# A change to a kernel

A Trainium2 kernel in raw Bass for eight cores. Each change is traced through the code before it is run; then its result is given, and at the end why.

## The inputs

From the reference program:

~~~python
kernel_name = 'mk_adj_preln_d4_adj_r2_ec4d1a'
~~~

The reference program's inputs, by name, type and shape, before any split over the cores:

~~~text
x: float32 [8, 1024, 128]
adj: int32 [8, 1024, 1024]
nodemask: float32 [8, 1024]
L0_gnn_weight: float32 [3, 128, 128]
L0_gnn_w_ih: float32 [384, 128]
L0_gnn_w_hh: float32 [384, 128]
L0_gnn_b_ih: float32 [384]
L0_gnn_b_hh: float32 [384]
L1_gnn_Wq: float32 [128, 128]
L1_gnn_Wk: float32 [128, 128]
L1_gnn_Wv: float32 [128, 128]
L1_gnn_Wo: float32 [128, 128]
L1_gnn_bo: float32 [128]
L2_gnn_W: float32 [128, 128]
L2_gnn_a: float32 [256, 1]
L3_gnn_W: float32 [128, 128]
L3_gnn_a: float32 [256, 1]
~~~

## The kernel

This version passes the check below. Parts that the changes do not touch are left out, as marked.

~~~python
from contextlib import ExitStack
from itertools import zip_longest
import concourse.bass as bass
from concourse import mybir
F32, BF16, F16, I32 = mybir.dt.float32, mybir.dt.bfloat16, mybir.dt.float16, mybir.dt.int32
ACT = mybir.ActivationFunctionType
ALU = mybir.AluOpType
P = 128
G, N, D = 8, 1024, 128
T = N // P
HALF = N // 2
TH = T // 2
LAYERS = 3
HEADS, HD = 8, 16
PAIRS = HEADS // 2
SLOT = 32
PARTS = 3
Q_BLOCKS = (0, 0, 1)
K_BLOCKS = (1, 0, 0)
ROWS = HD * len(Q_BLOCKS)
TOPS = 2
GROUP = P // 2
REST = HD * 2 * (PAIRS - 1)
TOP_UNIT = 64.0
LOW_TOP = -float(2 ** 21)
UNITS = 2 * PAIRS
ROW_BANKS, SCORE_BANKS = 3, 4
LAG = T // 2
UNIT_STEPS = T * PAIRS + LAG
AHEAD = 6
SLOPE = 0.2
EPS = 1e-5
NO_EDGE = -float(2 ** 100)
LOWEST = -3.0e38
LOW_F2 = -float(2 ** 70)
YBUFS, GBUFS = 8, 4
STEPS = 2 * T
RELUS_AHEAD = 4
TOP_AT = 5
NORM_FIRST = 3
WARM_START, WARM_SCORES, WARM_NORM, WARM_HALF = 21, 6, 20, 10
WARM_MAXIMA, WARM_ROWS = (7, 5), 4
WEXT = D + 3
PER_BANK = 3
STAGES = T
H_SCALE = float(2 ** 12)
PROBS = 16
OW = 132
GRU_COLS = {"ident": P, "wih_t": 3 * D, "w0_t": LAYERS * D, "whh_t": 3 * D, "bih": 3, "bhh": 3}
LATE_COLS = {"gat_wt": 2 * D, "gat_a": 4, "gat_arep": 4 * P, "wq": P + REST, "wk": P + REST, "wv": D, "wo": D,
             "wo_last": 2 * D, "bo": D, "slot_sum": P, "row_parts": 3}
def columns_of(tile, widths):
    at = 0
    for width in widths.values():
        yield tile[:, at:at + width]
        at += width
def build(nc, x, adj, adj_t, nodemask, gru_pack, late_pack, gat_w, out):
    with ExitStack() as ctx:
        def sb(name, shape, dt=F32):
            return ctx.enter_context(nc.sbuf_tensor(name, shape, dt))
        def sem(name):
            return ctx.enter_context(nc.semaphore(name))
        gru_s = sb("gru_s", [P, sum(GRU_COLS.values())])
        late_s = sb("late_s", [P, sum(LATE_COLS.values())])
        ident_s, wih_s, w0t_s, whh_s, bih_s, bhh_s = columns_of(gru_s, GRU_COLS)
        w0t_s = w0t_s.rearrange("p (l d) -> p l d", l=LAYERS)
        gwt_s, ga_s, garep_s, wq_s, wk_s, wv_s, wo_s, wo_last_s, bo_s, slotsum_s, rowparts_s = columns_of(late_s, LATE_COLS)
        gwt_s = gwt_s.rearrange("p (k d) -> p k d", k=2)
        ga_s = ga_s.rearrange("p (k c) -> p k c", k=2)
        garep_s = garep_s.rearrange("p (k c n) -> p k c n", k=2, c=2)
        wo_last_s = wo_last_s.rearrange("p (b d) -> p b d", b=2)
        brz_s = sb("brz_s", [P, 3])
        nbz_s = sb("nbz_s", [P, 1])
        gw_s = sb("gw_s", [P, 2, WEXT])
        warep_s = sb("warep_s", [P, 2, 2, P])
        identb_s = sb("identb_s", [P, P], BF16)
        minus_s = sb("minus_s", [PARTS, P], BF16)
        alone_col = sb("alone_col", [P, T], BF16)
        alone_row = sb("alone_row", [1, N], BF16)
        top_parts = sb("top_parts", [P, T, PARTS], BF16)
        top_row = sb("top_row", [PARTS, N], BF16)
        mask_s = sb("mask_s", [P, T])
        ones_s = sb("ones_s", [P, P])
        identh_s = sb("identh_s", [P, P], F16)
        minus_ident = sb("minus_ident", [P, P], F16)
        minus_lows = sb("minus_lows", [P, P], F16)
        ones_b = sb("ones_b", [P, PARTS], BF16)
        all_but_one = sb("all_but_one", [PARTS, 1])
        lone = sb("lone", [PARTS, N], BF16)
        top_units = sb("top_units", [TOPS, N], F16)
        rowsq = sb("rowsq", [P, 2])
        bound = sb("bound", [P, 2])
        grow = sb("grow", [P, 2])
        product = sb("product", [P, 1])
        shrink = sb("shrink", [P, 1])
        hsum = sb("hsum", [P, 2])
        vsum = sb("vsum", [1, HEADS, HD])
        vrest = sb("vrest", [1, HEADS, HD])
        vparts = sb("vparts", [1, PARTS, HEADS, SLOT], BF16)
        vsum_rows = sb("vsum_rows", [PARTS, HEADS, SLOT], BF16)
        edge01 = sb("edge01", [P, T, N], F16)
        noedge = sb("noedge", [P, T, N], BF16)
# ... lines 103 to 114 left out
        work = sb("work", [P, PROBS, HALF])
        q_rows = sb("q_rows", [P, PAIRS, N], F16)
        k_rows = sb("k_rows", [P, PAIRS, N], F16)
        qp = sb("qp", [P, 2, N], F16)
        kp = sb("kp", [P, 2, N], F16)
        vp = sb("vp", [P, T, HEADS, SLOT])
        rowmax = sb("rowmax", [P, 2, PAIRS, 2 * T])
        maxrest = sb("maxrest", [P, 2, 2 * TH])
        maxpart = sb("maxpart", [P, 2, 2 * TOPS * TH], F16)
# ... lines 124 to 134 left out
        psum = ctx.enter_context(nc.psum_tensor("banks", [P, 8, HALF], F32))
        halves = (slice(0, HALF), slice(HALF, N))
        quarters = (slice(0, HALF // 2), slice(HALF // 2, HALF))
        def two_banks(k):
            return psum[:, k:k + 2, :].rearrange("p a b -> p (a b)")
# ... lines 140 to 145 left out
        ctx_all = xn[:, :, :].rearrange("p t d -> p (t d)")
        squares = q_rows[:, PAIRS - 1, 0:4 * (P + REST)].bitcast(F32).rearrange("p (k c) -> p k c", k=2)
        f1row = qp[:, :, :].rearrange("p a n -> p (a n)").bitcast(F32)
        qmask_s, kmask_s, kunit_s = (rowparts_s[:, i:i + 1] for i in range(3))
# ... lines 150 to 154 left out
        WH_BANKS = len(wh_banks[0])
        f1_bank, f2_bank = (4, 7), (5, 6)
        last_sums, spread = 7, (4, 5, 6, 7)
        def score_bank(u):
            return (4, 7)[u % 2] if u < T else (4, 7, 5, 6)[u % 4]
        def sums(k, half):
            b = (bank_b, bank_a)[half][k][0]
            return psum[:, b:b + 2, 0:2 * OW].rearrange("p b (t c) -> p b t c", c=OW)
        gru_in, late_in = sem("gru_in"), sem("late_in")
        consts_ready, filled_s, folded, wfold_psum, wfold_ready = (
            sem(n) for n in ("consts_ready", "filled", "folded", "wfold_psum", "wfold_ready"))
        CONSTS, FILLS = 6, 14
        edge_ready, noedge_t_ready = sem("edge_ready"), sem("noedge_t_ready")
        x_in, stored = sem("x_in"), sem("stored")
        names = ("chain var_ready rstd_ready norm_ready turned hT_ready "
                 "hs_ready hnat_ready hi_ready lo_ready agg_ready aggT_ready hn_ready r_ready "
                 "n_ready z_ready rT_ready zT_ready wT_ready t_ready nT_ready h_ready back_ready "
                 "rowsq_ready sumsq_psum sumsq_saved bounded grow_ready product_ready shrink_ready weights_grown units_in "
                 "first_ready first_hi_ready rows0_ready proj_ready part1_ready rest_ready part2_ready rows_in maxpart_ready maxrow_ready rowmax_done "
                 "later_low later_rows hsum_ready crossed_in lone_psum lone_ready vsum_psum vsum_saved vsum_cut vsum_in "
                 "slot_ready slot_free v_psum v_ready score_ready prob_ready pv_done pair_saved "
                 "wh_psum wh_ready f2_ready f1_psum f1_ready fcol_saved alone_ready alone_psum alone_saved "
                 "small less_one top_ready top_psum toprow_ready gscore_ready relu_ready arg_ready gprob_ready "
                 "gpv_step gout_ready elu_out result_ready mask_in divided ctx_in rcp_ready spread_ready last_divided wo_ready gfold_ready").split()
        S = {n: sem(n) for n in names}
        stage_in = [sem(f"stage_in{k}") for k in range(STAGES)]
        stage_used = [sem(f"stage_used{k}") for k in range(STAGES)]
        max_in = [sem(f"max_in{u}") for u in range(UNITS)]
        def row_uses(unit):
            hp, half = divmod(unit, 2)
            return [("row", unit, hp, half * TH + i, a, h) for i in range(TH) for a in range(2) for h in range(2)]
        lead_uses = row_uses(0) + [("max", 0)] + row_uses(1)[:AHEAD]
        step_uses = row_uses(1)[AHEAD:]
        for unit in range(2, UNITS):
            rows = row_uses(unit)
            step_uses += rows[:2] + [("max", unit - 1)] + rows[2:]
        step_uses += [("max", UNITS - 1)] + [("sum", hp) for hp in range(PAIRS - 1)]
        slot_order = lead_uses + step_uses + [("sum", PAIRS - 1), ("wo",)]
        slot_at = {u: n for n, u in enumerate(slot_order)}
        def slot_bank(n):
            return n % ROW_BANKS
        def score_at(n):
            return ROW_BANKS + n % SCORE_BANKS
        def streams(step):
            at = [(half, *divmod(step - half * LAG, T)) for half in range(2)]
            return [(half, hp, kt) for half, hp, kt in at if step >= half * LAG and hp < PAIRS]
        jobs = [(step, half, hp, kt, a) for step in range(UNIT_STEPS) for a in (0, 1) for half, hp, kt in streams(step)]
        first_job = [sum(1 for j in jobs if j[0] < step) for step in range(UNIT_STEPS + 1)]
        def unit_ends(step):
            return [2 * hp + half for half, hp, kt in streams(step) if kt == T - 1]
        FIRST_ROWS = ((0, 0, 0), (1, 0, 2), (1, 1, 1))
        LATER_ROWS = 4
        rest_bank = ((3, 7), (5, 6))
        block = ctx.enter_context(nc.Block())
        gru_loads = [(gru_s[:], gru_pack)]
        late_loads = [(late_s[:], late_pack), (gw_s[:, :, 0:D], gat_w)]
        ROW_LOADS = 2 * (len(Q_BLOCKS) + len(K_BLOCKS))
        def rows_of(eng, keys, part):
            blocks, src, dst = ((Q_BLOCKS, qp, q_rows), (K_BLOCKS, kp, k_rows))[keys]
            eng.wait_ge(S[("part1_ready", "part2_ready")[part]], 2 * (keys + 1))
            for n, p in enumerate(blocks):
                if p == part:
                    for a in range(2):
                        eng.dma_start(dst[a * GROUP + n * HD:a * GROUP + (n + 1) * HD, 1:PAIRS, :],
                                      src[a * REST // 2:(a + 1) * REST // 2, part, :]).then_inc(S["rows_in"], 16)
        @block.sync
        def _(sp):
# ... lines 222 to 238 left out
            for a in range(2):
                for hp in range(1, PAIRS):
                    sp.dma_start(k_rows[a * GROUP + ROWS:a * GROUP + ROWS + TOPS, hp, :], top_units[:, :]).then_inc(S["units_in"], 16)
            def contexts(hp):
                sp.wait_ge(S["divided"], hp + 1)
                for j in range(4):
                    row = (2 * hp + j % 2) * HD
                    sp.dma_start(ctx_all[row:row + HD, halves[j // 2]], ctxn[SLOT * j:SLOT * j + HD, hp, :]).then_inc(S["ctx_in"], 16)
            def maxima_in(unit):
                hp, half = divmod(unit, 2)
                sp.wait_ge(S["maxrow_ready"], unit + 1)
                for a in range(2):
                    row = a * GROUP + ROWS
                    sp.dma_start(q_rows[row:row + TOPS, hp, halves[half]],
                                 maxrow[a * TOPS * TH:(a + 1) * TOPS * TH, unit % 2, :]).then_inc(max_in[unit], 16)
            for p in range(2):
                for keys in range(2):
# ... lines 256 to 258 left out
            sp.dma_start(vsum_rows[:, :, :], vparts[:, :, :, :]).then_inc(S["vsum_in"], 16)
            for unit in range(1, UNITS):
                maxima_in(unit)
            for hp in range(PAIRS - 1):
                contexts(hp)
            for h in range(2):
# ... lines 265 to 271 left out
            def deviations(*hs):
                for h in hs:
                    c = slice(h * TH, (h + 1) * TH)
                    norms[0] += 1
                    pool.wait_ge(S["var_ready"], norms[0])
                    pool.tensor_tensor(rstd[:, c], var[:, c], minus_half[:, c], ALU.pow).then_inc(S["rstd_ready"], 1)
# ... lines 278 to 324 left out
        def _(dve):
            v = nc.vector
            links = [0]
            def link(ins):
                links[0] += 1
                ins.then_inc(S["chain"], 1)
                dve.wait_ge(S["chain"], links[0])
            def chain():
                at = [0]
                def mark(ins):
                    links[0] += 1
                    ins.then_inc(S["chain"], 1)
                    at[0] = links[0]
                def before():
                    dve.wait_ge(S["chain"], at[0])
                return mark, before
            norms = [0]
            def normalise_steps(h, summed=False):
                ts = range(h * TH, (h + 1) * TH)
                c = slice(h * TH, (h + 1) * TH)
                mark, before = chain()
                if not summed:
                    for t in ts:
                        last = v.bn_stats(stats[:, t, :], xs[:, t, :])
                    mark(last)
                    yield
                    before()
                for t in ts:
                    last = v.bn_aggr(mv[:, t, :], stats[:, t, :])
                mark(last)
# ... lines 355 to 360 left out
                dve.wait_ge(S["rstd_ready"], n)
                for t in ts:
                    v.tensor_scalar(xn[:, t, :], xs[:, t, :], mv[:, t, 0:1], rstd[:, t:t + 1],
                                    ALU.subtract, ALU.mult).then_inc(S["norm_ready"], 1)
            def normalise(*hs, summed=False):
                for _ in zip_longest(*(normalise_steps(h, summed) for h in hs)):
                    pass
            def flat(tiles, h):
                return tiles[:, h * TH:(h + 1) * TH, :].rearrange("p t d -> p (t d)")
            dve.wait_ge(x_in, 16)
            normalise(0, 1)
            for h in range(2):
                dve.wait_ge(S["norm_ready"], TH * (h + 1))
                v.tensor_scalar(hs[:, halves[h]], flat(xn, h), 0.0, H_SCALE, ALU.max, ALU.mult).then_inc(S["hs_ready"], 1)
            dve.wait_ge(gru_in, 16 * len(gru_loads))
            v.tensor_tensor(brz_s[:], bih_s[:], bhh_s[:], ALU.add).then_inc(consts_ready, 1)
            dve.wait_ge(consts_ready, 1)
            v.tensor_scalar(nbz_s[:], brz_s[:, 1:2], -1.0, None, ALU.mult).then_inc(consts_ready, 1)
            for t in range(T):
                dve.wait_ge(stage_in[t], 16)
                v.tensor_scalar(edge01[:, t, :], stage[:, t, :], 0.0, None, ALU.not_equal).then_inc(edge_ready, 1)
                if t == 0:
                    for h in range(2):
                        dve.wait_ge(S["hi_ready"], h + 1)
                        v.tensor_tensor(h_lo[:, halves[h]], hs[:, halves[h]], h_hi[:, halves[h]], ALU.subtract
                                        ).then_inc(S["lo_ready"], 1)
            def no_edges(*ts):
                for t in ts:
                    v.tensor_scalar(noedge[:, t, :], stage[:, t, :], 0.0, NO_EDGE, ALU.is_le, ALU.mult
                                    ).then_inc(stage_used[t], 1)
# ... lines 391 to 394 left out
            for l in range(LAYERS):
# ... lines 396 to 401 left out
                if l == 1:
                    no_edges(*range(4, T))
                    dve.wait_ge(late_in, 16 * len(late_loads))
                    for keys in range(2):
                        v.tensor_tensor_reduce(squares[:, keys, :], w_rows[keys], w_rows[keys], 1.0, 0.0, ALU.mult, ALU.add,
# ... lines 407 to 430 left out
            for t in range(T):
                dve.wait_ge(stage_used[t], 1)
            def empty(use):
                n, kind = slot_at[use], use[0]
                bank = slot_bank(n)
                dve.wait_ge(S["slot_ready"], n + 1)
                if kind == "row":
                    _, unit, hp, t, a, h = use
                    if n >= 2:
                        dve.wait_ge(S["slot_free"], n - 1)
                    v.tensor_tensor_reduce(junk[:, n % 2, 0:HALF], psum[:, bank, :], noedge[:, t, halves[h]], 1.0, LOWEST,
                                           ALU.add, ALU.max, rowmax[:, h, hp, a * T + t:a * T + t + 1]
                                           ).then_inc(S["slot_free"], 1)
                elif kind == "max":
                    unit = use[1]
                    if unit >= 2:
                        dve.wait_ge(max_in[unit - 2], 16 * 2)
                    v.tensor_copy(maxrow[:, unit % 2, :], psum[0:2 * TOPS * TH, bank, :].bitcast(F16)[:, 0:P]
                                  ).then_inc(S["slot_free"], 1)
                    dve.wait_ge(S["slot_free"], n + 1)
                    dve.sem_inc(S["maxrow_ready"], 1)
                elif kind == "sum":
                    hp = use[1]
                    if hp:
                        dve.wait_ge(S["slot_free"], slot_at[("sum", hp - 1)] + 1)
                    link(v.reciprocal(rl[:], psum[:, bank, :]))
                    v.tensor_tensor(ctxn[:, hp, :], pvs[:, hp, :], rl[:], ALU.mult).then_inc(S["slot_free"], 1)
                    dve.wait_ge(S["slot_free"], n + 1)
                    dve.sem_inc(S["divided"], 1)
            def last_contexts():
                n = slot_at[("sum", PAIRS - 1)]
                hp = PAIRS - 1
                dve.wait_ge(S["slot_ready"], n + 1)
                link(v.reciprocal(rcp[:], psum[:, last_sums, 0:4 * TH]))
                v.tensor_copy(rl[:].rearrange("p (c r) -> p c r", r=SLOT), rcp[:, :, None].to_broadcast([P, 4 * TH, SLOT])
                              ).then_inc(S["rcp_ready"], 1)
                def divide(i):
                    c = slice(i * P, (i + 1) * P)
                    dve.wait_ge(S["spread_ready"], i + 1)
                    v.tensor_tensor(ctxn[:, hp, c], pvs[:, hp, c], psum[:, spread[i], 0:P], ALU.mult).then_inc(S["last_divided"], 1)
                def add(i):
                    dve.wait_ge(S["wo_ready"], i + 1)
                    x_i = xs[:, i:T:TH, :]
                    link(v.tensor_tensor(x_i, psum[:, i, 0:2 * P].rearrange("p (h d) -> p h d", h=2), x_i, ALU.add))
                    for t in (i, i + TH):
                        last = v.bn_stats(stats[:, t, :], xs[:, t, :])
                    return last
# ... lines 478 to 481 left out
                link(last)
            def cut_maxima(unit):
                hp, half = divmod(unit, 2)
                tops = [rowmax[:, h, hp, :].rearrange("p (a t) -> p a t", a=2)[:, :, half * TH:(half + 1) * TH] for h in range(2)]
                rest = maxrest[:, unit % 2, :].rearrange("p (a t) -> p a t", a=2)
                parts = maxpart[:, unit % 2, :].rearrange("p (a c t) -> p a c t", a=2, c=TOPS)
                dve.wait_ge(S["slot_free"], slot_at[("row", unit, hp, half * TH + TH - 1, 1, 1)] + 1)
                link(v.scalar_tensor_tensor(out=rest, in0=tops[0], scalar=LOW_TOP, in1=tops[1], op0=ALU.max, op1=ALU.max))
                link(v.tensor_scalar(parts[:, :, 0, :], rest, 1.0 / TOP_UNIT, None, ALU.mult))
                v.scalar_tensor_tensor(out=parts[:, :, 1, :], in0=parts[:, :, 0, :], scalar=-TOP_UNIT, in1=rest,
                                       op0=ALU.mult, op1=ALU.add).then_inc(S["maxpart_ready"], 1)
            dve.wait_ge(noedge_t_ready, T)
            for use in slot_order[:-2]:
                if use == ("max", 0):
                    cut_maxima(0)
                    dve.wait_ge(S["product_ready"], 1)
                    v.reciprocal(shrink[:], product[:]).then_inc(S["shrink_ready"], 1)
                empty(use)
                if use[0] == "row" and use[1] >= 1 and use[3:] == ((use[1] % 2) * TH + TH - 1, 1, 1):
                    cut_maxima(use[1])
            dve.wait_ge(S["slot_free"], slot_at[("row", 1, 0, T - 1, 1, 1)] + 1)
            link(v.tensor_tensor(gm[:], rowmax[:, 0, 0, 0:T], rowmax[:, 1, 0, 0:T], ALU.max))
            v.tensor_scalar(alone_col[:], gm[:], NO_EDGE / 2, NO_EDGE, ALU.is_lt, ALU.mult).then_inc(S["alone_ready"], 1)
            dve.wait_ge(late_in, 16 * len(late_loads))
            link(v.tensor_tensor(xs[:, :, :], xs[:, :, :], bo_s[:, None, :].to_broadcast([P, T, D]), ALU.add))
            last_contexts()
            normalise(0, 1, summed=True)
            for k in range(2):
                def row_maxima(t):
                    v.tensor_tensor_reduce(junk[:, t % 2, :], two_banks(f2_bank[0]), noedge[:, t, :], 1.0, LOW_F2,
                                           ALU.add, ALU.max, mf2[:, t:t + 1]).then_inc(S["rowmax_done"], 1)
# ... lines 513 to 526 left out
                def exponent(u):
                    dve.wait_ge(S["gscore_ready"], k * STEPS + u + 1)
                    dve.wait_ge(S["relu_ready"], k * STEPS + u + 1)
                    y = gy[:, u % YBUFS, :]
                    v.scalar_tensor_tensor(out=y, in0=psum[:, score_bank(u), :], scalar=fcol[:, u % T, 2:3], in1=y,
                                           op0=ALU.add, op1=ALU.add).then_inc(S["arg_ready"], 1)
# ... lines 533 to 598 left out
        def _(act):
            a = nc.scalar
            def turn_in(k, banks=(0, 1), hs=(0, 1)):
                for h in hs:
                    act.wait_ge(S["turned"], 2 * k + h + 1)
                    a.activation(hT[:, h * HALF:(h + 1) * HALF], psum[:, banks[h], :], ACT.Relu).then_inc(S["hT_ready"], 1)
# ... lines 605 to 612 left out
            for l in range(LAYERS):
# ... lines 614 to 617 left out
                for h in range(2):
# ... lines 619 to 624 left out
                    a.activation(zT[:, c], psum[:, 6 + h, :], ACT.Sigmoid, bias=brz_s[:, 1:2]).then_inc(S["zT_ready"], 1)
                    a.activation(wT[:, c], psum[:, 6 + h, :], ACT.Sigmoid, bias=nbz_s[:], scale=-1.0).then_inc(S["wT_ready"], 1)
                    act.wait_ge(S["t_ready"], 2 * l + h + 1)
                    a.activation(nT[:, c], tT[:, c], ACT.Tanh, bias=bih_s[:, 2:3]).then_inc(S["nT_ready"], 1)
# ... lines 629 to 647 left out
            def part(keys, h, p):
                out = (qp, kp)[keys][0:REST, p, halves[h]]
                act.wait_ge(S[("proj_ready", "rest_ready")[p]], 2 * keys + h + 1)
                a.copy(out, psum[0:REST, rest_bank[keys][h], :]).then_inc(S[("part1_ready", "part2_ready")[p]], 1)
            act.wait_ge(noedge_t_ready, T)
            for i, (keys, h, bank) in enumerate(FIRST_ROWS):
                act.wait_ge(S["first_ready"], i + 1)
                if keys:
                    a.activation(first_hi[:, i, :], psum[:, bank, :], ACT.Identity, bias=kunit_s).then_inc(S["first_hi_ready"], 1)
                else:
                    a.copy(first_hi[:, i, :], psum[:, bank, :]).then_inc(S["first_hi_ready"], 1)
            act.wait_ge(S["v_psum"], 2)
            a.copy(vp[:, :, :, 0:HD], two_banks(5).rearrange("p (t h d) -> p t h d", t=T, h=HEADS)).then_inc(S["v_ready"], 1)
            n = len(FIRST_ROWS)
            act.wait_ge(S["first_ready"], n + 1)
            a.copy(first_hi[:, n, :], psum[:, LATER_ROWS, :]).then_inc(S["first_hi_ready"], 1)
            part(0, 0, 0)
            act.wait_ge(S["later_low"], 1)
            a.copy(q_rows[:, 0, halves[1]], psum[:, LATER_ROWS, :]).then_inc(S["later_rows"], 1)
            part(0, 1, 0)
            for h in range(2):
                part(1, h, 0)
            for h in range(2):
                a.activation(workn[:, h, 0:HALF], hT[:, halves[h]], ACT.Copy, accum_out=hsum[:, h:h + 1]).then_inc(S["hsum_ready"], 1)
            for keys in range(2):
                for h in range(2):
                    part(keys, h, 1)
            act.wait_ge(S["vsum_psum"], 1)
            a.copy(vsum[:], psum[0:1, LATER_ROWS, 0:D].rearrange("p (h d) -> p h d", h=HEADS)).then_inc(S["vsum_saved"], 1)
            def save(unit):
                hp, half = divmod(unit, 2)
                rows = slice(half * GROUP, (half + 1) * GROUP)
                act.wait_ge(S["pv_done"], hp * T + half * LAG + T)
                a.copy(pvs[rows, hp, :], psum[rows, 7, :]).then_inc(S["pair_saved"], 1)
            act.wait_ge(S["shrink_ready"], 1)
            for n, (step, half, hp, kt, _) in enumerate(jobs):
                act.wait_ge(S["score_ready"], n + 1)
                if n >= PROBS:
                    act.wait_ge(S["pv_done"], jobs[n - PROBS][0] + 1)
                a.activation(work[:, n % PROBS, :], psum[:, score_at(n), :], ACT.Exp, scale=shrink[:]).then_inc(S["prob_ready"], 1)
                if step >= 2 and n == first_job[step] + 1:
                    for unit in unit_ends(step - 2):
                        save(unit)
            save(UNITS - 1)
            act.wait_ge(S["alone_psum"], 1)
            a.copy(alone_row[:], psum[0:1, 7, :].bitcast(BF16)).then_inc(S["alone_saved"], 1)
            for k in range(2):
                turn_in(2 + k, bank_a[k], (0, 1) if k == 0 else (1,))
                def projected(b):
                    tiles = slice(b * PER_BANK, min((b + 1) * PER_BANK, T))
                    n = tiles.stop - tiles.start
                    return tiles, psum[:, wh_banks[k][b], 0:n * WEXT].rearrange("p (t c) -> p t c", c=WEXT)
                def columns(b):
                    act.wait_ge(S["wh_psum"], WH_BANKS * k + b + 1)
                    tiles, o = projected(b)
                    a.copy(fcol[:, tiles, :], o[:, :, D:WEXT]).then_inc(S["fcol_saved"], 1)
                def states(b):
                    tiles, o = projected(b)
                    a.copy(wh[:, tiles, 0:D], o[:, :, 0:D]).then_inc(S["wh_ready"], 1)
                for h in range(2):
                    act.wait_ge(S["f1_psum"], 2 * k + h + 1)
                    a.copy(f1row[:, halves[h]], psum[:, f1_bank[h], :]).then_inc(S["f1_ready"], 1)
                def relu(u):
                    if u >= YBUFS:
                        act.wait_ge(S["gprob_ready"], k * STEPS + u - YBUFS + 1)
                    a.activation(gy[:, u % YBUFS, :], f1row[:, halves[u // T]], ACT.Relu, bias=fcol[:, u % T, 1:2]
                                 ).then_inc(S["relu_ready"], 1)
                def top_rows(half):
                    act.wait_ge(S["top_psum"], 2 * k + half + 1)
                    a.copy(top_row[:, halves[half]], psum[0:PARTS, bank_a[k][1], :].bitcast(BF16)[:, 0:HALF]
                           ).then_inc(S["toprow_ready"], 1)
                columns(0)
# ... lines 720 to 732 left out
                for u in range(STEPS):
                    act.wait_ge(S["arg_ready"], k * STEPS + u + 1)
                    if u >= GBUFS:
                        act.wait_ge(S["gpv_step"], k * STEPS + u - GBUFS + 1)
                    a.activation(gp[:, u % GBUFS, :], gy[:, u % YBUFS, :], ACT.Exp).then_inc(S["gprob_ready"], 1)
                    if u == TOP_AT:
                        top_rows(1)
                    if u + RELUS_AHEAD < STEPS:
                        relu(u + RELUS_AHEAD)
                    if k == 0 and u == T + 5:
                        act.wait_ge(S["gout_ready"], 1)
                        a.activation(gexp[:, 0, :], gup[:, 0, :], ACT.Exp).then_inc(S["elu_out"], 1)
                if k == 0:
                    turn_in(3, bank_a[1], (0,))
                    act.wait_ge(S["gout_ready"], 2)
                    a.activation(gexp[:, 1, :], gup[:, 1, :], ACT.Exp).then_inc(S["elu_out"], 1)
        @block.tensor
        def _(pe):
            mm = nc.tensor.matmul
            def keep_warm(n, bank, source=edge01[:, 0, :]):
                for _ in range(n):
                    mm(psum[:, bank, :], source[:, 0:P], source[:, 0:HALF], start=True, stop=True)
            def turn_out(k, banks=(0, 1), hs=(0, 1)):
                for h in hs:
                    for t in range(TH):
                        pe.wait_ge(S["norm_ready"], k * T + h * TH + t + 1)
                        last = nc.tensor.transpose(psum[:, banks[h], t * P:(t + 1) * P], xn[:, h * TH + t, :], ident_s[:])
                    last.then_inc(S["turned"], 1)
            pe.wait_ge(filled_s, 1)
            keep_warm(WARM_START, 2, qp[:, 0, :])
            pe.wait_ge(gru_in, 16 * len(gru_loads))
            for l in range(LAYERS):
                last = mm(psum[:, 4 + l, 0:3 * D], w0t_s[:, l, :], wih_s[:], start=True, stop=True)
            last.then_inc(wfold_psum, 1)
            turn_out(0)
            def tiles_of(h):
                return range(h * TH, (h + 1) * TH)
            def natural(l, h):
                pe.wait_ge(S["h_ready"], 2 * (l - 1) + h + 1)
                for t in range(TH):
                    last = nc.tensor.transpose(psum[:, h, t * P:(t + 1) * P],
                                               hT[:, (h * TH + t) * P:(h * TH + t + 1) * P], ident_s[:])
                return last
            def state_gates(h):
                for gate in range(2):
                    mm(psum[:, 4 + 2 * gate + h, :], whh_s[:, gate * D:(gate + 1) * D], hT[:, halves[h]], start=True, stop=False)
            def aggregate(l, sources, targets):
                for m, ready in ((h_hi, "hi_ready"), (h_lo, "lo_ready")):
                    for s in sources:
                        pe.wait_ge(S[ready], 2 * l + s // TH + 1)
                        if l == 0:
                            pe.wait_ge(edge_ready, s + 1)
                        for h in targets:
                            last = mm(psum[:, 2 + h, :], m[:, s * P:(s + 1) * P], edge01[:, s, halves[h]],
                                      start=(m is h_hi and s == 0), stop=(m is h_lo and s == T - 1))
                return last
            def input_gates(l, h):
                c = halves[h]
                pe.wait_ge(S["lo_ready"], 2 * l + h + 1)
                mm(psum[:, h, :], whh_s[:, 2 * D:3 * D], hT[:, c], start=True, stop=True).then_inc(S["hn_ready"], 1)
                pe.wait_ge(S["aggT_ready"], 2 * l + h + 1)
                mm(psum[:, 4 + h, :], wfold_s[:, l, 0:D], aggT[:, c], start=False, stop=True).then_inc(S["r_ready"], 1)
                mm(psum[:, 2 + h, :], wfold_s[:, l, 2 * D:3 * D], aggT[:, c], start=True, stop=True).then_inc(S["n_ready"], 1)
                mm(psum[:, 6 + h, :], wfold_s[:, l, D:2 * D], aggT[:, c], start=False, stop=True).then_inc(S["z_ready"], 1)
# ... lines 797 to 819 left out
            def lone_rows(h):
                for t in range(T):
                    pe.wait_ge(noedge_t_ready, t + 1)
                    last = mm(psum[0:PARTS, 5 - h, :], ones_b[:], noedge_t[:, t, halves[h]], start=(t == 0), stop=(t == T - 1))
                last.then_inc(S["lone_psum"], 1)
# ... lines 825 to 827 left out
            natural(LAYERS, 1).then_inc(S["back_ready"], 1)
            pe.wait_ge(late_in, 16 * len(late_loads))
            for k in range(2):
                mm(psum[:, 6 + k, 0:2 * P], gwt_s[:, k, :], garep_s[:, k, :, :].rearrange("p c n -> p (c n)"), start=True, stop=True)
                last = mm(psum[:, 6 + k, 2 * P:2 * P + 2], gwt_s[:, k, :], ga_s[:, k, :], start=True, stop=True)
            last.then_inc(folded, 1)
            pe.wait_ge(S["sumsq_saved"], 1)
            lone_rows(1)
            turn_out(1)
            def slots_free(n):
                before = [m for m in range(n) if slot_bank(m) == slot_bank(n)]
                if before:
                    pe.wait_ge(S["slot_free"], before[-1] + 1)
            def row_product(use):
                _, unit, hp, t, a, h = use
                rows = slice(a * GROUP, a * GROUP + ROWS)
                return mm(psum[:, slot_bank(slot_at[use]), :], q_rows[rows, hp, t * P:(t + 1) * P],
                          k_rows[rows, hp, halves[h]], start=True, stop=True)
            def fill(use):
                n, kind = slot_at[use], use[0]
                bank = slot_bank(n)
                slots_free(n)
                if kind == "row":
                    last = row_product(use)
                elif kind == "max":
                    pe.wait_ge(S["maxpart_ready"], use[1] + 1)
                    last = nc.tensor.transpose(psum[0:2 * TOPS * TH, bank, :].bitcast(F16)[:, 0:P],
                                               maxpart[:, use[1] % 2, :], identh_s[:])
                elif kind == "sum":
                    pe.wait_ge(S["pair_saved"], 2 * use[1] + 2)
                    last = mm(psum[:, bank, :], slotsum_s[:], pvs[:, use[1], :], start=True, stop=True)
                last.then_inc(S["slot_ready"], 1)
            def project():
                rows = (PAIRS - 1) * 2 * HD
                pe.wait_ge(S["slot_free"], slot_at[("sum", PAIRS - 2)] + 1)
                pe.wait_ge(S["ctx_in"], 16 * 4 * (PAIRS - 1))
                pe.wait_ge(S["prob_ready"], len(jobs) - 3)
                for t in range(T):
                    mm(psum[:, t % TH, t // TH * P:(t // TH + 1) * P], ctx_all[0:rows, t * P:(t + 1) * P], wo_s[0:rows, :],
                       start=(t < TH), stop=False, skip_group_check=True)
            def project_last():
                hp = PAIRS - 1
                pe.wait_ge(S["pair_saved"], UNITS)
                for i in range(TH):
                    last = mm(psum[:, last_sums, 4 * i:4 * (i + 1)], pvs[:, hp, i * P:(i + 1) * P], slotsum_s[:, 0:P:SLOT],
                              start=True, stop=True)
                last.then_inc(S["slot_ready"], 1)
                pe.wait_ge(S["rcp_ready"], 1)
                for i in range(TH):
                    mm(psum[:, spread[i], 0:P], rl[:, i * P:(i + 1) * P], ident_s[:],
                       start=True, stop=True).then_inc(S["spread_ready"], 1)
                for i in range(TH):
                    pe.wait_ge(S["last_divided"], i + 1)
                    for h in range(2):
                        last = mm(psum[:, i, h * P:(h + 1) * P], ctxn[:, hp, i * P:(i + 1) * P], wo_last_s[:, h, :],
                                  start=False, stop=True, skip_group_check=True)
                    last.then_inc(S["wo_ready"], 1)
            def values(h):
                for t in range(TH):
                    last = mm(psum[:, 5 + h, t * P:(t + 1) * P], hT[:, (h * TH + t) * P:(h * TH + t + 1) * P],
                              wv_s[:], start=True, stop=True)
                last.then_inc(S["v_psum"], 1)
            def mask(n):
                _, half, hp, kt, a = jobs[n]
                if n >= SCORE_BANKS:
                    pe.wait_ge(S["prob_ready"], n - SCORE_BANKS + 1)
                for r in range(2):
                    rows, cols = slice(r * GROUP, (r + 1) * GROUP), slice((r ^ half) * GROUP, ((r ^ half) + 1) * GROUP)
                    edges = (noedge_t[rows, kt, halves[0]], crossed[rows, kt, :])[half]
                    mm(psum[cols, score_at(n), :], identb_s[rows, rows], edges, start=True, stop=False, skip_group_check=True)
            def score(n):
                _, half, hp, kt, a = jobs[n]
                rows = slice(a * GROUP, a * GROUP + ROWS + TOPS)
                mm(psum[:, score_at(n), :], k_rows[rows, hp, kt * P:(kt + 1) * P], q_rows[rows, hp, halves[half]],
                   start=False, stop=True, skip_group_check=True).then_inc(S["score_ready"], 1)
            def context(step):
                pe.wait_ge(S["prob_ready"], first_job[step + 1])
                if step == 0:
                    pe.wait_ge(S["vsum_in"], 16)
                ns = range(first_job[step], first_job[step + 1])
                for n in ns:
                    _, half, hp, kt, a = jobs[n]
                    if kt == 0:
                        if hp:
                            pe.wait_ge(S["pair_saved"], 2 * hp + half - 1)
                        j = 2 * half + a
                        mm(psum[SLOT * j:SLOT * (j + 1), 7, :], vsum_rows[:, 2 * hp + a, :], lone[:, halves[half]],
                           start=True, stop=False, skip_group_check=True)
                for n in ns:
                    _, half, hp, kt, a = jobs[n]
                    j = 2 * half + a
                    last = mm(psum[SLOT * j:SLOT * (j + 1), 7, :], vp[:, kt, 2 * hp + a, :], work[:, n % PROBS, :],
                              start=False, stop=(kt == T - 1), skip_group_check=True)
                last.then_inc(S["pv_done"], 1)
# ... lines 922 to 929 left out
            pe.wait_ge(consts_ready, CONSTS)
            def later_rows():
                mm(psum[:, LATER_ROWS, :], w_rows[0][:, 0:P], hT[:, halves[1]], start=True, stop=False, skip_group_check=True
                   ).then_inc(S["first_ready"], 1)
            def later_low():
                n = len(FIRST_ROWS)
                pe.wait_ge(S["first_hi_ready"], n + 1)
                mm(psum[:, LATER_ROWS, :], minus_lows[:], first_hi[:, n, :], start=False, stop=True, skip_group_check=True
                   ).then_inc(S["later_low"], 1)
            def project_rest(keys, h):
                if keys:
                    pe.wait_ge(S["v_ready"], 1)
                mm(psum[0:REST, rest_bank[keys][h], :], w_rows[keys][:, P:P + REST], hT[:, halves[h]], start=True, stop=False,
                   skip_group_check=True).then_inc(S["proj_ready"], 1)
            def rest_low(keys):
                for h in range(2):
                    pe.wait_ge(S["part1_ready"], 2 * keys + h + 1)
                    mm(psum[0:REST, rest_bank[keys][h], :], minus_ident[0:REST, 0:REST], (qp, kp)[keys][0:REST, 0, halves[h]],
                       start=False, stop=True, skip_group_check=True).then_inc(S["rest_ready"], 1)
            def value_sums():
                pe.wait_ge(S["later_rows"], 1)
                pe.wait_ge(S["hsum_ready"], 2)
                for h in range(2):
                    last = mm(psum[0:1, LATER_ROWS, 0:D], hsum[:, h:h + 1], wv_s[:], start=(h == 0), stop=(h == 1))
                last.then_inc(S["vsum_psum"], 1)
            rows = iter(lead_uses)
            def next_rows(n):
                for _ in range(n):
                    fill(next(rows))
            pe.wait_ge(S["rows0_ready"], len(FIRST_ROWS))
            next_rows(2)
            later_rows()
            next_rows(2)
            project_rest(0, 0)
            next_rows(2)
            later_low()
            project_rest(0, 1)
            next_rows(2)
            project_rest(1, 0)
            next_rows(2)
            project_rest(1, 1)
            next_rows(2)
            rest_low(0)
            next_rows(2)
            rest_low(1)
            next_rows(3)
            value_sums()
            next_rows(AHEAD)
            pe.wait_ge(S["vsum_saved"], 1)
            keep_warm(WARM_SCORES, 7)
            todo = list(step_uses)
            for step in range(UNIT_STEPS):
                for half, hp, kt in streams(step):
                    if kt == 0 and half and not hp:
                        pe.wait_ge(S["crossed_in"], 16 * 2)
                    if kt == 0:
                        pe.wait_ge(max_in[2 * hp + half], 16 * 2)
                ns = list(range(first_job[step], first_job[step + 1]))
                for turn in range(2):
                    rows = []
                    while todo and len(rows) < 2:
                        if todo[0][0] == "sum" and step < T * todo[0][1] + LAG + T + 2:
                            break
                        use = todo.pop(0)
                        if use[0] == "row":
                            rows.append(use)
                        else:
                            fill(use)
                            if use[0] == "sum":
                                break
                    a = 1 - rows[0][4] if rows else turn
                    now = [n for n in ns if jobs[n][4] == a]
                    if not todo and len(ns) == 2:
                        now = ns if turn == 0 else []
                    if rows and rows[0] == row_uses(2)[0]:
                        pe.wait_ge(S["rows_in"], 16 * ROW_LOADS)
                        pe.wait_ge(S["units_in"], 16 * 2 * (PAIRS - 1))
                    for n in now:
                        mask(n)
                    for i in range(2):
                        if i < len(rows):
                            slots_free(slot_at[rows[i]])
                            row_product(rows[i]).then_inc(S["slot_ready"], 1)
                        if i < len(now):
                            score(now[i])
                    if step and turn:
                        context(step - 1)
                if step == UNIT_STEPS - 1:
                    project()
            context(UNIT_STEPS - 1)
            project_last()
            pe.wait_ge(S["alone_ready"], 1)
            for t in range(T):
                last = nc.tensor.transpose(psum[0:1, 7, :].bitcast(BF16)[:, t * P:(t + 1) * P], alone_col[:, t:t + 1], identb_s[:])
            last.then_inc(S["alone_psum"], 1)
            keep_warm(WARM_NORM, 4)
            for k in range(2):
                a_banks = bank_a[k]
                def less_rows(bank, rows):
                    return mm(psum[:, bank, :], minus_s[0:rows.shape[0], :], rows, start=False, stop=True, skip_group_check=True)
                def columns_of(f, bank, h):
                    return mm(psum[:, bank, :], warep_s[:, k, f, :], hT[:, halves[h]], start=True, stop=(f == 1), skip_group_check=True)
                def f2_of(h):
                    pe.wait_ge(S["hT_ready"], 2 * (2 + k) + h + 1)
                    columns_of(1, f2_bank[h], h).then_inc(S["f2_ready"], 1)
                def f1_of(h):
                    pe.wait_ge(S["alone_saved"], 1)
                    columns_of(0, f1_bank[h], h)
                    less_rows(f1_bank[h], alone_row[:, halves[h]]).then_inc(S["f1_psum"], 1)
                if k == 0:
                    turn_out(2 + k, a_banks)
                    for h in range(2):
                        f2_of(h)
                    for h in range(2):
                        f1_of(h)
                else:
                    pe.wait_ge(S["arg_ready"], k * STEPS)
                    turn_out(2 + k, a_banks, (0,))
                    f2_of(0)
                    f1_of(0)
                    keep_warm(WARM_HALF, f1_bank[1])
                    turn_out(2 + k, a_banks, (1,))
                    f2_of(1)
# ... lines 1053 to 1075 left out
                def continue_rows():
                    pe.wait_ge(S["wh_ready"], WH_BANKS * (k + 1))
                    keep_warm(WARM_ROWS, wh_banks[k][2])
                def top_rows(half):
                    pe.wait_ge(S["top_ready"], 2 * k + half + 1)
                    for i in range(TH):
                        last = nc.tensor.transpose(psum[0:PARTS, a_banks[1], :].bitcast(BF16)[:, i * P:(i + 1) * P],
                                                   top_parts[:, half * TH + i, :], identb_s[:])
                    last.then_inc(S["top_psum"], 1)
                keep_warm(WARM_MAXIMA[0], score_bank(0))
                pe.wait_ge(S["rowmax_done"], k * T + TH)
                keep_warm(WARM_MAXIMA[1], score_bank(0))
                top_rows(0)
                for u in range(2):
                    gat_scores(u)
                issued = 2
                for u in range(STEPS):
# ... lines 1093 to 1100 left out
                    for i in range(TH):
                        last = mm(o[:, i // 2, i % 2, 0:D + 1], gp[:, u % GBUFS, i * P:(i + 1) * P], wh[:, t, 0:D + 1],
                                  start=(t == 0 and i % 2 == 0), stop=(t == T - 1), skip_group_check=True)
                    last.then_inc(S["gpv_step"], 1)
def kernel(x, adj, nodemask, L0_gnn_weight, L0_gnn_w_ih, L0_gnn_w_hh, L0_gnn_b_ih, L0_gnn_b_hh,
# ... lines 1106 to 1109 left out
    def by_row(w):
        pairs = w.reshape(D, PAIRS, 2, HD)
        first = np.zeros((D, 2, GROUP), w.dtype)
        first[:, :, :ROWS] = np.tile(pairs[:, 0], (1, 1, ROWS // HD))
        rest = pairs[:, 1:].transpose(0, 2, 3, 1)
        return np.concatenate([first.reshape(D, P), rest.reshape(D, REST)], axis=1)
    def row_parts():
        o = np.zeros((2, GROUP, 3), f32)
        for i, blocks in enumerate((Q_BLOCKS, K_BLOCKS)):
            for n, p in enumerate(blocks):
                o[:, n * HD:(n + 1) * HD, i] = -p
        o[:, ROWS:ROWS + TOPS, 1] = 1
        o[:, ROWS:ROWS + TOPS, 2] = -TOP_UNIT, -1
        return o.reshape(P, 3)
    def last_rows(w):
        o = np.zeros((2, 2, 2, SLOT, D), w.dtype)
        for b in range(2):
            o[b, b, :, :HD] = w.reshape(PAIRS, 2, HD, D)[PAIRS - 1]
        return o.reshape(2, P, D).transpose(1, 0, 2)
    f32 = np.float32
# ... lines 1130 to 1142 left out
    def side_by_side(parts, widths):
        return np.concatenate([parts[name].reshape(P, width) for name, width in widths.items()], axis=1)
# ... lines 1145 to 1153 left out
    for name, a in arrays.items():
        for core in range(G):
            feeds[core]["in_" + name] = np.ascontiguousarray(a[core] if name in per_graph else a)
        shape = feeds[0]["in_" + name].shape
        args.append(nc.dram_tensor("in_" + name, shape, mybir.dt.from_np(a.dtype), kind="ExternalInput").ap())
    out = nc.dram_tensor("out", (P, T, D), F32, kind="ExternalOutput").ap()
    build(nc, *args, out)
    results = run(nc, feeds, core_ids=list(range(G))).results
    return np.stack([r["out"].transpose(1, 0, 2).reshape(N, D) for r in results])
~~~

## The check

Each version is built for the chip and then run in the instruction-level simulator with its race detector on. The run must end, and the outputs must be finite and agree with the reference within bounds. A version can fail by a data race, a semaphore race, a deadlock, NaN or inf, wrong values, a read of memory that it has not written, or a refusal by the build. The simulator fills memory that was never written with NaN and refuses most reads of bytes that still belong to an earlier tile.

## Change 1, to the kernel above

~~~diff
--- before.py
+++ after.py
@@ -38,7 +38,7 @@
 RELUS_AHEAD = 4
 TOP_AT = 5
 NORM_FIRST = 3
-WARM_START, WARM_SCORES, WARM_NORM, WARM_HALF = 21, 6, 20, 10
+WARM_START, WARM_TOPS, WARM_SCORES, WARM_NORM, WARM_HALF = 21, 8, 6, 20, 10
 WARM_MAXIMA, WARM_ROWS = (7, 5), 4
 WEXT = D + 3
 PER_BANK = 3
@@ -70,6 +70,7 @@
         garep_s = garep_s.rearrange("p (k c n) -> p k c n", k=2, c=2)
         wo_last_s = wo_last_s.rearrange("p (b d) -> p b d", b=2)
         brz_s = sb("brz_s", [P, 3])
+        exp_first = sb("exp_first", [P, 1])
         nbz_s = sb("nbz_s", [P, 1])
         gw_s = sb("gw_s", [P, 2, WEXT])
         warep_s = sb("warep_s", [P, 2, 2, P])
@@ -188,6 +189,7 @@
         for unit in range(2, UNITS):
             rows = row_uses(unit)
             step_uses += rows[:2] + [("max", unit - 1)] + rows[2:]
+        last_max = len(step_uses)
         step_uses += [("max", UNITS - 1)] + [("sum", hp) for hp in range(PAIRS - 1)]
         slot_order = lead_uses + step_uses + [("sum", PAIRS - 1), ("wo",)]
         slot_at = {u: n for n, u in enumerate(slot_order)}
@@ -679,15 +681,16 @@
                 rows = slice(half * GROUP, (half + 1) * GROUP)
                 act.wait_ge(S["pv_done"], hp * T + half * LAG + T)
                 a.copy(pvs[rows, hp, :], psum[rows, 7, :]).then_inc(S["pair_saved"], 1)
+            a.activation(exp_first[:], nbz_s[:], ACT.Exp)
             act.wait_ge(S["shrink_ready"], 1)
             for n, (step, half, hp, kt, _) in enumerate(jobs):
+                if step >= 2 and n == first_job[step]:
+                    for unit in unit_ends(step - 2):
+                        save(unit)
                 act.wait_ge(S["score_ready"], n + 1)
                 if n >= PROBS:
                     act.wait_ge(S["pv_done"], jobs[n - PROBS][0] + 1)
                 a.activation(work[:, n % PROBS, :], psum[:, score_at(n), :], ACT.Exp, scale=shrink[:]).then_inc(S["prob_ready"], 1)
-                if step >= 2 and n == first_job[step] + 1:
-                    for unit in unit_ends(step - 2):
-                        save(unit)
             save(UNITS - 1)
             act.wait_ge(S["alone_psum"], 1)
             a.copy(alone_row[:], psum[0:1, 7, :].bitcast(BF16)).then_inc(S["alone_saved"], 1)
@@ -857,25 +860,29 @@
                     pe.wait_ge(S["pair_saved"], 2 * use[1] + 2)
                     last = mm(psum[:, bank, :], slotsum_s[:], pvs[:, use[1], :], start=True, stop=True)
                 last.then_inc(S["slot_ready"], 1)
-            def project():
+            def project(*ts):
                 rows = (PAIRS - 1) * 2 * HD
-                pe.wait_ge(S["slot_free"], slot_at[("sum", PAIRS - 2)] + 1)
-                pe.wait_ge(S["ctx_in"], 16 * 4 * (PAIRS - 1))
-                pe.wait_ge(S["prob_ready"], len(jobs) - 3)
-                for t in range(T):
+                if ts[0] == 0:
+                    pe.wait_ge(S["slot_free"], slot_at[("sum", PAIRS - 2)] + 1)
+                    pe.wait_ge(S["ctx_in"], 16 * 4 * (PAIRS - 1))
+                    pe.wait_ge(S["prob_ready"], len(jobs))
+                for t in ts:
                     mm(psum[:, t % TH, t // TH * P:(t // TH + 1) * P], ctx_all[0:rows, t * P:(t + 1) * P], wo_s[0:rows, :],
                        start=(t < TH), stop=False, skip_group_check=True)
             def project_last():
                 hp = PAIRS - 1
+                project(0, 1, 2)
                 pe.wait_ge(S["pair_saved"], UNITS)
                 for i in range(TH):
                     last = mm(psum[:, last_sums, 4 * i:4 * (i + 1)], pvs[:, hp, i * P:(i + 1) * P], slotsum_s[:, 0:P:SLOT],
                               start=True, stop=True)
                 last.then_inc(S["slot_ready"], 1)
+                project(3, 4, 5)
                 pe.wait_ge(S["rcp_ready"], 1)
                 for i in range(TH):
                     mm(psum[:, spread[i], 0:P], rl[:, i * P:(i + 1) * P], ident_s[:],
                        start=True, stop=True).then_inc(S["spread_ready"], 1)
+                project(6, 7)
                 for i in range(TH):
                     pe.wait_ge(S["last_divided"], i + 1)
                     for h in range(2):
@@ -972,12 +979,15 @@
             rest_low(0)
             next_rows(2)
             rest_low(1)
-            next_rows(3)
+            next_rows(2)
+            pe.wait_ge(S["later_rows"], 1)
+            keep_warm(WARM_TOPS, LATER_ROWS)
+            next_rows(1)
             value_sums()
             next_rows(AHEAD)
             pe.wait_ge(S["vsum_saved"], 1)
             keep_warm(WARM_SCORES, 7)
-            todo = list(step_uses)
+            todo = step_uses[:last_max] + [("turn",)] + step_uses[last_max:]
             for step in range(UNIT_STEPS):
                 for half, hp, kt in streams(step):
                     if kt == 0 and half and not hp:
@@ -991,6 +1001,8 @@
                         if todo[0][0] == "sum" and step < T * todo[0][1] + LAG + T + 2:
                             break
                         use = todo.pop(0)
+                        if use[0] == "turn":
+                            break
                         if use[0] == "row":
                             rows.append(use)
                         else:
@@ -1014,8 +1026,6 @@
                             score(now[i])
                     if step and turn:
                         context(step - 1)
-                if step == UNIT_STEPS - 1:
-                    project()
             context(UNIT_STEPS - 1)
             project_last()
             pe.wait_ge(S["alone_ready"], 1)
~~~

### Trace

1. Hunks in order.
   - Constants: `WARM_TOPS` = 8 joins the tuple.
   - `exp_first`: a new SBUF tile [128, 1] fp32.
   - `last_max = len(step_uses)` is taken before the last max and the sums are appended.
   - ACT: an Exp of `nbz_s` into `exp_first`; `save` moves ahead of the first exponential of a step (bank 7, `pv_done`, `pair_saved`).
   - PE: `project` is split into (0,1,2), (3,4,5), (6,7) inside `project_last`, and its `prob_ready` wait becomes `len(jobs)` (banks 0-3, beside banks 7 and 4-7).
   - PE: `keep_warm(WARM_TOPS, LATER_ROWS)` writes bank 4 behind a `later_rows` wait.
   - PE: a `("turn",)` marker enters `todo` and ends a turn.
   - PE: the old `project()` call at the last step is gone.

2. Constants. Five names unpack five values (21, 8, 6, 20, 10). `exp_first` adds 4 bytes of data per partition. `last_max` is an index only, and `slot_order` is still built from `step_uses` without the marker, so `slot_at` and the DVE order do not change.

3. The new Exp. Is `nbz_s` written and ordered before this read? DVE writes it with the second `consts_ready` increment. ACT has just passed `act.wait_ge(S["vsum_psum"], 1)`, which PE raises in `value_sums()`, after `pe.wait_ge(consts_ready, CONSTS)` with CONSTS = 6. The write is thus ordered through PE. The function is an fp32 SBUF ACTIVATE with one column. `exp_first` has no reader or second writer in the printed lines, so the missing increment leaves nothing unordered.

4. The moved `save`. With T = 8, LAG = 4, `UNIT_STEPS` = 36. Jobs: 4·2 + 28·4 + 4·2 = 128.
   - Unit 0 ends at step 7. ACT now saves before job `first_job[9]`, waiting `pv_done` ≥ 8. `context(7)` gives that value, and PE emits it at step 8, turn 1.
   - Does PE need a step 9 exponential before it emits `context(7)`? Masks of step 8 wait for `prob_ready` n−3, which are earlier jobs; `context(7)` waits `first_job[8]`. None depends on step 9.
   - Middle, unit 5: it ends at 27 and is saved at the head of step 29. PE at step 28 emits `context(27)`.
   - Last: unit 6 ends at 31 and is saved at 33; unit 7 ends at 35 and goes through the unchanged `save(UNITS - 1)`.
   Each step has jobs, so `n == first_job[step]` holds once per step and no unit is skipped or saved twice.

5. Does the earlier save alter bank 7 safety? A new unit's first write waits `pair_saved` ≥ 2·hp + half − 1. For unit 2 (hp 1, half 0) that is 1, the save of unit 0. The other half may be written during the read, but it occupies other partitions: 0-63 against 64-127. The Trainium skill's PSUM page states that different quadrants of one bank may be accessed at once. Closed.

6. The marker. Step uses hold 10 + 96 = 106 rows, two per turn: 53 turns, ending at step 26, turn 0. At step 26, turn 1, max 7 is filled, then `("turn",)` is popped and the loop breaks. The test `todo[0][0] == "sum" and ...` stops short on the marker, so its missing index 1 is never read. `rows` is empty, so `a = turn` = 1, the half not yet issued.
   - Sum 0 needs step ≥ 14 and goes at step 27, turn 0; sum 1 needs ≥ 22 and goes at 27, turn 1; sum 2 needs ≥ 30 and goes at 30, turn 0.
   - Its `pair_saved` ≥ 6 comes from step 29's save, before any step 30 work.
   - At step 30 `ns` has four jobs, so the `not todo and len(ns) == 2` branch begins only at step 32. No job is dropped.
   - Max 7 still enters before PE waits on `max_in[7]` at step 28.

7. `keep_warm(8, 4)`. Could ACT still read bank 4? Readers there are the `first_hi` copy, the copy into `q_rows[:, 0, halves[1]]` that raises `later_rows`, and later the `vsum` copy. The wait on `later_rows` ≥ 1 covers the first two, ACT's queue being strict FIFO and the increment firing on completion. Can the wait hang? `rest_low(1)` already required `part1_ready` 4, which ACT raises after `later_rows`, so it is already met.
   The operands are `edge01[:, 0, :]`, F16 zeros and ones: 128 stationary columns, 512 moving, one full bank.

8. Does leftover data in bank 4 reach `vsum`? `value_sums` opens with `start=(h == 0)` on partition 0, columns 0:128. It overwrites them, and h = 1 accumulates. Matmuls complete in program order on PE. The first later mask in bank 4 is job 1, issued after `vsum_saved`; its `start=True` overwrites both halves of the bank. `next_rows(2)` plus `next_rows(1)` keeps the old total of 3.

9. `project` moved. Bank reuse: `slot_free` through sum 2 means DVE has emptied every row slot in banks 0-2. `prob_ready` ≥ 128 means ACT has finished with banks 3-6; `context(35)` had waited for the same value, so no new block arises. `ctx_in` ≥ 192 needs sum 2's division, filled at step 30. Nothing in that chain needs a later PE instruction.

10. The split accumulations. t = 0, 1, 2 open banks 0, 1, 2 with `start=True`. The `last_sums` matmuls open bank 7 only. t = 3 opens bank 3; t = 4, 5 write columns 128:256 of banks 0, 1 with `start=False`, where the openings cleared the bits, so they overwrite. Spread matmuls use banks 4-7. t = 6, 7 finish banks 2, 3. Then `wo_last_s` products add to both halves of bank i, every one already filled. No opening falls between a bank's first and last addition.

11. Concurrent reads. During t = 3-5 DVE reads bank 7 for the reciprocal; during t = 6, 7 it divides from banks 4-7. PE writes banks 0-3 then. Spread into bank 7 follows `rcp_ready`, raised after the linked reciprocal. `add(i)` reads bank i only after `wo_ready` i+1.

12. `ctx_all` is `xn`, which the next normalisation overwrites. Could that overtake t = 7's read? That read precedes every `wo_ready` increment on PE, and matmuls complete in order; DVE's printed `add` waits on `wo_ready`. The loop calling `add` in `last_contexts` is partly left out, but the diff does not touch it.

13. Weighing: no fault was found. The riskiest new access is the bank 4 warm-up beside ACT's copy, closed by `pe.wait_ge(S["later_rows"], 1)`. Next comes the split projection, closed by the order of the openings in banks 0-3. The forecast is that the version passes.

Verdict before the run: it passes the check (chance of passing: 92 in 100).

### Result

The version passed the check. It also gave the right result on a Trainium2 chip.

## Why change 1 passed

A near version failed with a data race:

~~~text
PsumBankConflict: PSUM bank conflict (core 0): PE WRITE(banks) and the earlier Activation READ(banks) both use PSUM bank 7, partitions 0-31, and nothing orders them: the earlier instruction is Activation instruction #70 and engine PE is only synchronized with Activation instructions through #66.
Prior Instruction I-1386 : ACT TensorCopy wait:S[rest_ready]>=2 out=[dt.float16@qp_set+1536:[[2048, 96], [1, 512]]] in=[dt.float32@banks_set+3584:[[4096, 96], [1, 512]]]  update:S[part2_ready]++1
[cut]
~~~

From that version to this one:

~~~diff
--- before.py
+++ after.py
@@ -981,5 +981,6 @@
             rest_low(1)
             next_rows(2)
-            keep_warm(WARM_TOPS, 7)
+            pe.wait_ge(S["later_rows"], 1)
+            keep_warm(WARM_TOPS, LATER_ROWS)
             next_rows(1)
             value_sums()
~~~

The change could most easily have broken at the new warm-up. The rule, from the message and the Trainium skill's PSUM page, is that two engines must be ordered whenever they use one bank in one 32-partition quadrant.

While PE runs the warm-up, two other uses of PSUM matter. Row products hold banks 0-2 (`n % ROW_BANKS`). ACT's `part(keys, h, 1)` copies read `rest_bank = ((3, 7), (5, 6))`, so banks 3, 7, 5 and 6. That leaves bank 4, and `keep_warm(WARM_TOPS, LATER_ROWS)` writes there.

Bank 4's earlier ACT copies end with the one raising `later_rows`, which `pe.wait_ge(S["later_rows"], 1)` orders. That order was already implied: `rest_low(1)` waits `part1_ready` 4, raised later on ACT's in-order queue. So the choice of bank decides.

The near version wrote bank 7. The message names I-1386, which waits `rest_ready` 2, reads offset 3584 = 7·512 over 96 partitions and raises `part2_ready`: this is `part(0, 1, 1)`. PE was synchronized only through ACT #66. By the printed order #66 is `part(1, 1, 0)`, then two `hsum` activations, `part(0, 0, 1)`, and #70. Nothing on PE waits for that copy there; `keep_warm(WARM_SCORES, 7)` is safe because it follows `vsum_saved`, raised after all the part copies.

The trace in hindsight. Step 7 decided it, with step 8 for the data left in bank 4. One detail of step 6 is false: `last_max` is taken before `("max", UNITS - 1)` is appended, so `("turn",)` stands ahead of max 7 in `todo`. At step 26, turn 1, only the marker is popped; max 7 is filled at step 27, turn 0, just before sum 0. The places given for the sums still hold, and max 7 still comes before the `max_in[7]` wait at step 28, so the step's conclusion stands. Recounted: 128 jobs, 106 row uses and 53 turns, unit saves at steps 9, 29 and 33, and `ctx_in` 192 all hold. Step 7 names the copies that lead to `later_rows` but does not set bank 4 against banks 3, 7, 5 and 6, which ACT is still reading; that is what the near version shows. Bank 4 also held `lone_rows(1)`, whose reader is among the left-out lines. Step 12 rests partly on the left-out loop in `last_contexts`; the clean run settles it for the checker, and the chip run gave the right result.

To carry over. When filler matmuls are added to keep TensorE busy, list the PSUM banks that other engines may still be reading at that point, and check that the filler's bank is outside that list or ordered by a wait the PE has already passed.
